# A change to a kernel

A Trainium2 kernel in raw Bass for eight cores. Each change is traced through the code before it is run; then its result is given, and at the end why.

## The kernel

This version passes the check below. Parts that the changes do not touch are left out, as marked.

~~~python
import math
from contextlib import ExitStack
import concourse.bass as bass
from concourse import mybir
F32 = mybir.dt.float32
F32R = mybir.dt.float32r
F16 = mybir.dt.float16
I32 = mybir.dt.int32
ALU = mybir.AluOpType
ACT = mybir.ActivationFunctionType
AX = mybir.AxisListType
CORES = 8
P = 128
CHUNK = 512
LN_EPS = 1e-5
RMS_EPS = 1e-6
TOP_K = 6
GUESS_SCALE = -0.5 * math.log(2.0) / 2 ** 23
GUESS_BIAS = 0.5 * math.log(2.0) * (127 - 0.043)
def xattn_moe_program(nc, x, ctx_t, w_kqv, gate_t, w_moe, eye, out):
    N, D = x.shape
    _, KT, M = ctx_t.shape
    E = gate_t.shape[2]
    UNITS = w_moe.shape[0]
    CHUNKS = UNITS // 3
    FE = CHUNKS * CHUNK // E
    FT = CHUNK // P
    H = 32
    HD = D // H
    HV = HD + 1
    MT = [(r, min(P, M - r)) for r in range(0, M, P)]
    MTS = len(MT)
    PAIRS = H // 2
    GH = 4
    HG = H // GH
    STEP = [(g, t) for t in range(2) for g in range(2)] + [(2, 0), (2, 1)] + [(g, 2) for g in range(3)]
    STEP += [(g, t) for g in range(3, HG) for t in range(MTS)]
    STEPS = len(STEP)
    LAST_STEP = [STEP.index((g, MTS - 1)) for g in range(HG)]
    SB, PR = 3, 5
    OUT_GROUPS = [range(0, 4), range(4, 6), range(6, 7), range(7, HG)]
    ITEMS = [("k", 0), ("q", 0), ("k", 1), ("k", 2)]
    ROWS = [N if kind == "q" else MT[t][1] for kind, t in ITEMS]
    CASES = [(0, 0), (0, 1), (1, 0)]
    RAW, RAW_LATER = 7, 2
    RAW_ALL = RAW + RAW_LATER
    FIRST_LATER = 10
    SLOT_ORDER = [2, 3, 0, 1, 4, 5]
    SLOTS = len(SLOT_ORDER)
    SLOT_K, SLOT_V = 0, 1
    HI_ON_DVE = (0, 1, 2)
    assert D == KT * P == CHUNK and MTS == 3 and UNITS * CHUNK == 3 * E * FE and FT == KT and 4 * GH * HV <= CHUNK
    order = []
    for j in range(CHUNKS):
        order += [(j, 0), (j, 1)] + ([(j - 1, 2)] if j else [])
    order.append((CHUNKS - 1, 2))
    unit_at = {unit: u for u, unit in enumerate(order)}
    with ExitStack() as ctx:
        def sem(name):
            return ctx.enter_context(nc.semaphore(name))
        def tensors(stack):
            return (lambda name, shape, dt=F32: stack.enter_context(nc.sbuf_tensor(name, shape, dt)),
                    lambda name, shape, dt=F32: stack.enter_context(nc.psum_tensor(name, shape, dt)))
        sb, _ = tensors(ctx)
        id32 = sb("id32", [P, P])
# ... lines 66 to 78 left out
        carrier = sb("carrier", [1, 1])
        raw = [sb(f"raw{i}", [P, KT, CHUNK]) for i in range(RAW)]
        parts = [[sb(f"w_hi{i}", [P, KT, CHUNK], F32R), sb(f"w_lo{i}", [P, KT, CHUNK], F32R)] for i in range(3)]
        staging = ExitStack()
        sb, _ = tensors(staging)
        w_k, w_q, w_v = [sb(f"w_{n}", [P, KT, D]) for n in "kqv"]
        staging.close()
        sb, _ = tensors(ctx)
        parts.append([sb("w_hi3", [P, KT, CHUNK], F32R), sb("w_lo3", [P, KT, CHUNK], F32R)])
        probs = [sb(f"probs{i}", [P, GH * N]) for i in range(PR)]
        lg, pexp, cw, rest = sb("lg", [N, E]), sb("pexp", [N, E]), sb("cw", [N, E]), sb("rest", [N, E + 2])
        proj_base, proj = nc.sbuf_base, ExitStack()
        sb, _ = tensors(proj)
        c_t = sb("c_t", [P, KT, M])
        c_parts = [sb("c_hi", [P, KT, M], F32R), sb("c_lo", [P, KT, M], F32R)]
        q_stack = sb("q_stack", [N, H, 4, HD], F16)
# ... lines 95 to 103 left out
        sb, _ = tensors(ctx)
        parts += [[sb(f"w_hi{i}", [P, KT, CHUNK], F32R), sb(f"w_lo{i}", [P, KT, CHUNK], F32R)] for i in (4, 5)]
        att = ExitStack()
        sb, ps = tensors(att)
        sb("proj_left", [P, (proj_base + proj_bytes - nc.sbuf_base + 3) // 4])
        k_t = sb("k_t", [P, PAIRS, M], F16)
        q_blk = sb("q_blk", [P, PAIRS, 2 * N], F16)
        v_ext = sb("v_ext", [P, MTS, H * HV])
        o_inv = sb("o_inv", [N, H])
        kq_bank = ps("kq_bank", [P, 4, 512])
        tr_bank = [ps(f"tr_bank{i}", [P, 8 * P], F16) for i in range(2)]
        v_bank = ps("v_bank", [P, 2, 512])
        att.close()
        banks = ExitStack()
        _, ps = tensors(banks)
        s_bank = ps("s_bank", [P, SB, 512])
        o_last = ps("o_last", [P, 512])
        ps("tr_left", [P, 512])
        o_bank = ps("o_bank", [P, 3, 512])
        banks.close()
        sb, ps = tensors(ctx)
        raw += [sb(f"raw{i}", [P, KT, CHUNK]) for i in range(RAW, RAW_ALL)]
        a_parts = [[sb(f"a_hi{i}", [P, FT, N], F32R), sb(f"a_lo{i}", [P, FT, N], F32R)] for i in range(2)]
        silu_g = [sb(f"silu_g{i}", [N, CHUNK]) for i in range(2)]
        act = [sb(f"act{i}", [N, CHUNK]) for i in range(2)]
        tail = ExitStack()
        _, ps = tensors(tail)
        ps("later_g_bank", [P, 2, 512])
        ht_bank = ps("ht_bank", [P, 2, 512])
        tail.close()
        _, ps = tensors(ctx)
# ... lines 135 to 143 left out
        consts, id16_made, table_loaded = sem("consts"), sem("id16_made"), sem("table_loaded")
        bn_x, var_x, rstd_x, xn_made = sem("bn_x"), sem("var_x"), sem("rstd_x"), sem("xn_made")
        xt_done, xt_made = sem("xt_done"), sem("xt_made")
        kq_done, v_done = sem("kq_done"), sem("v_done")
        c_hi_made, c_lo_made, wk_hi_made, wk_lo_made = sem("c_hi_made"), sem("c_lo_made"), sem("wk_hi_made"), sem("wk_lo_made")
        wv_hi_made, wv_lo_made = sem("wv_hi_made"), sem("wv_lo_made")
        warm_made, sq_made, sums_made = sem("warm_made"), sem("sq_made"), sem("sums_made")
        guess_made, newton = sem("guess_made"), sem("newton")
        rinv_made, kn_made, p_hi_made, p_lo_made = sem("rinv_made"), sem("kn_made"), sem("p_hi_made"), sem("p_lo_made")
        tr_done, k_doubled = sem("tr_done"), sem("k_doubled")
        evacuated = [sem(f"evacuated{r}") for r in range(2)]
        v_copied, scores_done, probs_made, pv_done = sem("v_copied"), sem("scores_done"), sem("probs_made"), sem("pv_done")
        o_inv_made, o_normed, x1_made = sem("o_inv_made"), sem("o_normed"), sem("x1_made")
        bn_h, var_h, rstd_h, hn_made = sem("bn_h"), sem("var_h"), sem("rstd_h"), sem("hn_made")
        ht_done, ht_made, h_hi_made, h_lo_made = sem("ht_done"), sem("ht_made"), sem("h_hi_made"), sem("h_lo_made")
        lg_done, lg_made, negm_made, pexp_made = sem("lg_done"), sem("lg_made"), sem("negm_made"), sem("pexp_made")
        gate_step, rest_made, cw_made = sem("gate_step"), sem("rest_made"), sem("cw_made")
        hi_made, hi_made_dve, lo_made = sem("hi_made"), sem("hi_made_dve"), sem("lo_made")
        g_done, u_done, d_done = sem("g_done"), sem("u_done"), sem("d_done")
        silu_made, act_made = sem("silu_made"), sem("act_made")
        at_done, a_hi_made, a_lo_made = sem("at_done"), sem("a_hi_made"), sem("a_lo_made")
        y_done, y_made, out_written = sem("y_done"), sem("y_made"), sem("out_written")
        block = ctx.enter_context(nc.Block())
        def wait(eng, semaphore, value):
            if value > 0:
                eng.wait_ge(semaphore, value)
        def carry_wait():
            nc.vector.memset(carrier[:, :], 0.0)
        def raw_index(u):
            if u < FIRST_LATER:
                return u % RAW
            n = (u - FIRST_LATER) % RAW_ALL
            return RAW + n if n < RAW_LATER else (FIRST_LATER + n - RAW_LATER) % RAW
        def raw_before(u):
            return max((n for n in range(u) if raw_index(n) == raw_index(u)), default=None)
        def wait_raw(eng, u):
            eng.wait_ge(raw_in[raw_index(u)], 16 * sum(raw_index(n) == raw_index(u) for n in range(u + 1)))
        def part(u, which):
            return parts[SLOT_ORDER[u % SLOTS]][which]
        def slot_free(eng, u):
            if u >= SLOTS:
                j, which = order[u - SLOTS]
                eng.wait_ge((g_done, u_done, d_done)[which], j + 1)
            elif SLOT_ORDER[u] in (SLOT_K, 3):
                eng.wait_ge(kq_done, len(ITEMS))
            elif SLOT_ORDER[u] == SLOT_V:
                eng.wait_ge(v_done, MTS)
            elif SLOT_ORDER[u] in (4, 5):
                eng.wait_ge(v_done, MTS)
                eng.wait_ge(tr_done, 2 * len(ITEMS))
        def turned(p, r):
            rows, src = ROWS[p], tr_bank[r][:, :].rearrange("p (a t) -> p a t", a=8)
            pairs = slice(8 * r, 8 * r + 8)
            if ITEMS[p][0] == "k":
                r0 = MT[ITEMS[p][1]][0]
                return [(k_t[:, pairs, r0:r0 + rows], src[:, :, 0:rows])]
            return [(q_blk[64 * h:64 * h + 64, pairs, h * N:(h + 1) * N], src[64 * h:64 * h + 64, :, 0:N]) for h in range(2)]
        def v_product(t):
            bank = v_bank[:, t, :] if t < 2 else kq_bank[:, len(ITEMS) - 1, :]
            return bank[0:MT[t][1], :]
        def out_group(g):
            return [g in groups for groups in OUT_GROUPS].index(True)
        def o_sums(b):
            return (o_bank[0:N, 1, :], o_bank[0:N, 2, :], o_bank[0:N, 0, :], o_last[0:N, :])[b]
        def hi_count(u):
            return sum((n in HI_ON_DVE) == (u in HI_ON_DVE) for n in range(u + 1))
        def last_y(i):
            return (lg_bank[0:N, 0:D // 2], g_bank[0:N, CHUNKS % 2, 0:D // 2])[i]
        def segments(j):
            cuts = sorted({0, CHUNK} | {e * FE - j * CHUNK for e in range(E) if 0 < e * FE - j * CHUNK < CHUNK})
            return [(a, b, (j * CHUNK + a) // FE) for a, b in zip(cuts, cuts[1:])]
        @block.sync
        def _(sp):
            for k in range(KT):
                sp.dma_start(c_t[:, k, :], ctx_t[:, k, :]).then_inc(c_in[k], 16)
                sp.dma_start(w_k[:, k, :], w_kqv[0][:, k, :]).then_inc(wk_in[k], 16)
                if k == 0:
                    sp.dma_start(x_in_sb[:, :], x).then_inc(x_in, 16)
                    sp.dma_start(id32[:, :], eye).then_inc(eye_in, 16)
            for k in range(KT):
                sp.dma_start(w_q[:, k, :], w_kqv[1][:, k, :]).then_inc(wq_in[k], 16)
            for i in range(2):
                ks = slice(i * KT // 2, (i + 1) * KT // 2)
                sp.dma_start(w_v[:, ks, :], w_kqv[2][:, ks, :]).then_inc(wv_in[i], 16)
            sp.dma_start(gate_w[:, :, :], gate_t).then_inc(gate_in, 16)
            for u, (j, which) in enumerate(order):
                i, before = raw_index(u), raw_before(u)
                if before is not None:
                    sp.wait_ge(lo_made, before + 1)
                elif i >= RAW:
                    sp.wait_ge(scores_done, STEPS)
                sp.dma_start(raw[i][:, :, :], w_moe[3 * j + which]).then_inc(raw_in[i], 16)
            for i in range(2):
                cols = slice(i * D // 2, (i + 1) * D // 2)
                sp.wait_ge(y_made, i + 1)
                sp.dma_start(out[:, cols], x1[:, cols]).then_inc(out_written, 16)
            sp.wait_ge(out_written, 2 * 16)
        @block.gpsimd
        def _(pool):
            nc.gpsimd.memset(minus_half[:, :], -0.5).then_inc(consts, 1)
            nc.gpsimd.memset(guess_bias[:, :], GUESS_BIAS).then_inc(consts, 1)
            nc.gpsimd.memset(ms[:, :, :], 1.0).then_inc(consts, 1)
            for i in range(2):
                nc.gpsimd.memset(sq[i][:, :, HD:HV], RMS_EPS).then_inc(consts, 1)
            pool.wait_ge(consts, 2)
            def layer_scale(rstd_b, var_made, scale_made):
                pool.wait_ge(var_made, 1)
                nc.gpsimd.tensor_tensor(rstd_b[:, 1:2], rstd_b[:, 0:1], minus_half[0:N, 0:1], ALU.pow).then_inc(scale_made, 1)
            layer_scale(rstd_xb, var_x, rstd_x)
            nc.gpsimd.memset(q_blk[:, :, :], 0.0).then_inc(consts, 1)
            nc.gpsimd.memset(v_ext[:, :, 0:H * HV].rearrange("p t (h v) -> p t h v", v=HV)[:, :, :, HD:HV], 1.0).then_inc(consts, 1)
            nc.gpsimd.memset(sc_ext[:, E:E + 1], -1.0).then_inc(consts, 1)
            nc.gpsimd.memset(sc_ext[:, E + 1:E + 2], -2.0).then_inc(consts, 1)
            nc.gpsimd.memset(top_s[:, TOP_K:TOP_K + 1], -1.0).then_inc(consts, 1)
            nc.gpsimd.memset(top_s[:, TOP_K + 1:8], -2.0).then_inc(consts, 1)
            for p in range(len(ITEMS)):
                v, y, done = ms[:, p, :], guess[:, p, :], 7 * p
                pool.wait_ge(guess_made, p + 1)
                wait(pool, rinv_made, p)
                for k in range(2):
                    nc.gpsimd.tensor_tensor(nt[0][:, :], v, y, ALU.mult).then_inc(newton, 1)
                    pool.wait_ge(newton, done + 4 * k + 1)
                    nc.gpsimd.tensor_tensor(nt[1][:, :], nt[0][:, :], y, ALU.mult).then_inc(newton, 1)
                    pool.wait_ge(newton, done + 4 * k + 2)
                    nc.gpsimd.tensor_scalar(nt[0][:, :], nt[1][:, :], -0.5, 1.5, ALU.mult, ALU.add).then_inc(newton, 1)
                    pool.wait_ge(newton, done + 4 * k + 3)
                    if k == 0:
                        nc.gpsimd.tensor_tensor(nt[2][:, :], nt[0][:, :], y, ALU.mult).then_inc(newton, 1)
                        pool.wait_ge(newton, done + 4)
                        y = nt[2][:, :]
                    else:
                        nc.gpsimd.tensor_tensor(rinv[:, p, :], nt[0][:, :], y, ALU.mult).then_inc(rinv_made, 1)
            layer_scale(rstd_hb, var_h, rstd_h)
        CONSTS_SQ, CONSTS_Q, CONSTS_V, CONSTS_TOP = 5, 6, 7, 11
        @block.scalar
        def _(sc):
            sc.wait_ge(consts, 2)
            nc.scalar.activation(neg_m[:, :], guess_bias[0:N, :], ACT.Exp).then_inc(table_loaded, 1)
            sc.wait_ge(table_loaded, 1)
            def split_hi(u):
                wait_raw(sc, u)
                slot_free(sc, u)
                nc.scalar.activation(part(u, 0)[:, :, :], raw[raw_index(u)][:, :, :], ACT.Copy).then_inc(hi_made, 1)
            def squares(p):
                rows = ROWS[p]
                sc.wait_ge(kq_done, p + 1)
                wait(sc, sums_made, p - 1)
                if p == 0:
                    sc.wait_ge(consts, CONSTS_SQ)
                nc.scalar.activation(sq[p % 2][0:rows, :, 0:HD], kq_bank[0:rows, p, :].rearrange("p (h d) -> p h d", d=HD),
                                     ACT.Square, scale=float(HD) ** -0.5).then_inc(sq_made, 1)
            def rsqrt_guess(p):
                sc.wait_ge(sums_made, p + 1)
                nc.scalar.activation(guess[:, p, :], ms[:, p, :].bitcast(I32), ACT.Exp, scale=GUESS_SCALE,
                                     bias=guess_bias[:, :]).then_inc(guess_made, 1)
            def part_hi(p):
                rows, q = ROWS[p], ITEMS[p][0] == "q"
                sc.wait_ge(kn_made, p + 1)
                src = kn[p % 2][0:rows, :].rearrange("p (h d) -> p h d", d=HD)
                if q:
                    dst, src = q_stack[:, :, 0:2, :], src.unsqueeze(2).broadcast_to([rows, H, 2, HD])
                else:
                    if ITEMS[p][1] == 2:
                        sc.wait_ge(tr_done, 2)
                    dst = k_stack[ITEMS[p][1] % 2][0:rows, :, 0, :]
                nc.scalar.activation(dst, src, ACT.Copy).then_inc(p_hi_made, 1)
            def evacuate(p, r):
                sc.wait_ge(tr_done, 2 * p + r + 1)
                for dst, src in turned(p, r):
                    last = nc.scalar.activation(dst, src, ACT.Copy)
                last.then_inc(evacuated[r], 1)
            def copy_v(t):
                rows = MT[t][1]
                sc.wait_ge(v_done, t + 1)
                nc.scalar.activation(v_ext[0:rows, t, 0:H * HV].rearrange("p (h v) -> p h v", v=HV)[:, :, 0:HD], v_product(t).rearrange("p (h d) -> p h d", d=HD),
                                     ACT.Copy).then_inc(v_copied, 1)
            def exps(s):
                rows = MT[STEP[s][1]][1]
                sc.wait_ge(scores_done, s + 1)
                if s == 0:
                    sc.wait_ge(wv_lo_made, 2)
                wait(sc, pv_done, s - PR + 1)
                nc.scalar.activation(probs[s % PR][0:rows, :], s_bank[0:rows, s % SB, 0:GH * N], ACT.Exp,
                                     scale=float(HD) ** -0.5).then_inc(probs_made, 1)
            def context_hi(i):
                ks = slice(i * KT // 2, (i + 1) * KT // 2)
                for k in range(i * KT // 2, (i + 1) * KT // 2):
                    sc.wait_ge(c_in[k], 16)
                nc.scalar.activation(c_parts[0][:, ks, :], c_t[:, ks, :], ACT.Copy).then_inc(c_hi_made, 1)
            def value_weights_hi(i):
                ks = slice(i * KT // 2, (i + 1) * KT // 2)
                sc.wait_ge(wv_in[i], 16)
                nc.scalar.activation(parts[SLOT_V][0][:, ks, :], w_v[:, ks, :], ACT.Copy).then_inc(wv_hi_made, 1)
            def key_weights_hi(i):
                ks = slice(i * KT // 2, (i + 1) * KT // 2)
                for k in range(i * KT // 2, (i + 1) * KT // 2):
                    sc.wait_ge(wk_in[k], 16)
                nc.scalar.activation(parts[SLOT_K][0][:, ks, :], w_k[:, ks, :], ACT.Copy).then_inc(wk_hi_made, 1)
            for i in range(2):
                context_hi(i)
# ... lines 344 to 358 left out
            part_hi(2)
            sc.wait_ge(consts, CONSTS_Q)
            evacuate(1, 1)
            copy_v(0)
            exps(0)
            part_hi(3)
            exps(1)
            copy_v(1)
            evacuate(2, 1)
            for s in range(2, STEPS):
                exps(s)
                if s == 7:
                    copy_v(2)
            split_hi(3)
            for i in range(2):
                sc.wait_ge(ht_done, i + 1)
                ks = slice(i * KT // 2, (i + 1) * KT // 2)
                nc.scalar.activation(h_parts[0][:, ks, :].rearrange("p k t -> p (k t)"), ht_bank[:, i, 0:KT // 2 * N],
                                     ACT.Copy).then_inc(h_hi_made, 1)
            for i in range(2):
                ks = slice(i * KT // 2, (i + 1) * KT // 2)
                sc.wait_ge(h_lo_made, i + 1)
                nc.scalar.activation(ht[:, ks, :].rearrange("p k t -> p (k t)"), ht_bank[:, i, 0:KT // 2 * N], ACT.Copy).then_inc(ht_made, 1)
            split_hi(4)
            sc.wait_ge(negm_made, 1)
            nc.scalar.activation(pexp[:, :], lg[:, :], ACT.Exp, bias=neg_m[:, :], accum_out=pinv[:, 0:1]).then_inc(pexp_made, 1)
            def act_hi(j):
                sc.wait_ge(at_done, j + 1)
                if j >= 2:
                    sc.wait_ge(d_done, j - 1)
                nc.scalar.activation(a_parts[j % 2][0][:, :, :].rearrange("p k t -> p (k t)"), at_bank[:, j % 2, 0:FT * N],
                                     ACT.Copy).then_inc(a_hi_made, 1)
            sc.wait_ge(rstd_h, 1)
            ahead = 5
            for j in range(CHUNKS):
                if j > 0:
                    act_hi(j - 1)
                sc.wait_ge(g_done, j + 1)
                wait(sc, act_made, j - 1)
                nc.scalar.activation(silu_g[j % 2][:, :], g_bank[0:N, j % 2, :], ACT.Silu, scale=rstd_hb[:, 1:2]).then_inc(silu_made, 1)
                mine = range(ahead, min(ahead + (3 if j > 0 else 2), UNITS))
# ... lines 400 to 404 left out
        def _(dve):
            def split_hi(u):
                wait_raw(dve, u)
                slot_free(dve, u)
                nc.vector.tensor_copy(part(u, 0)[:, :, :], raw[raw_index(u)][:, :, :]).then_inc(hi_made_dve, 1)
            def split_lo(u):
                dve.wait_ge(hi_made_dve if u in HI_ON_DVE else hi_made, hi_count(u))
                nc.vector.tensor_tensor(part(u, 1)[:, :, :], raw[raw_index(u)][:, :, :], part(u, 0)[:, :, :].bitcast(F32),
                                        ALU.subtract).then_inc(lo_made, 1)
            def sums(p):
                rows = ROWS[p]
                dve.wait_ge(sq_made, p + 1)
                if p == 0:
                    dve.wait_ge(consts, CONSTS_SQ)
                nc.vector.tensor_reduce(ms[0:rows, p, :], sq[p % 2][0:rows, :, :], AX.X, ALU.add).then_inc(sums_made, 1)
            def normed(p):
                rows = ROWS[p]
                dve.wait_ge(rinv_made, p + 1)
                wait(dve, p_hi_made, p - 1)
                wait(dve, p_lo_made, p - 1)
                nc.vector.tensor_tensor(kn[p % 2][0:rows, :].rearrange("p (h d) -> p h d", d=HD),
                                        kq_bank[0:rows, p, :].rearrange("p (h d) -> p h d", d=HD),
                                        rinv[0:rows, p, :].unsqueeze(2).broadcast_to([rows, H, HD]), ALU.mult).then_inc(kn_made, 1)
            def part_lo(p):
                rows, q = ROWS[p], ITEMS[p][0] == "q"
# ... lines 430 to 442 left out
            def evacuate(p, r):
                dve.wait_ge(tr_done, 2 * p + r + 1)
                for dst, src in turned(p, r):
                    last = nc.vector.tensor_copy(dst, src)
                last.then_inc(evacuated[r], 1)
            def outputs(b):
                groups = OUT_GROUPS[b]
                heads = slice(groups[0] * GH, (groups[-1] + 1) * GH)
                cols = slice(heads.start * HD, heads.stop * HD)
                dve.wait_ge(pv_done, LAST_STEP[groups[-1]] + 1)
                acc = o_sums(b)[:, 0:(heads.stop - heads.start) * HV].rearrange("p (h v) -> p h v", v=HV)
                nc.vector.reciprocal(o_inv[:, heads].unsqueeze(2), acc[:, :, HD:HV]).then_inc(o_inv_made, 1)
                dve.wait_ge(o_inv_made, b + 1)
                nc.vector.tensor_tensor(x1[:, cols].rearrange("p (h d) -> p h d", d=HD), acc[:, :, 0:HD],
                                        o_inv[:, heads].unsqueeze(2).broadcast_to([N, len(groups) * GH, HD]), ALU.mult).then_inc(o_normed, 1)
                dve.wait_ge(o_normed, b + 1)
                nc.vector.tensor_tensor(x1[:, cols], x1[:, cols], x_in_sb[:, cols], ALU.add).then_inc(x1_made, 1)
                dve.wait_ge(x1_made, b + 1)
                nc.vector.bn_stats(stats_h[:, b, :], x1[:, cols]).then_inc(bn_h, 1)
            def context_lo(i):
                ks = slice(i * KT // 2, (i + 1) * KT // 2)
                dve.wait_ge(c_hi_made, i + 1)
                nc.vector.tensor_tensor(c_parts[1][:, ks, :], c_t[:, ks, :], c_parts[0][:, ks, :].bitcast(F32),
                                        ALU.subtract).then_inc(c_lo_made, 1)
            def key_weights_lo(i):
                ks = slice(i * KT // 2, (i + 1) * KT // 2)
                dve.wait_ge(wk_hi_made, i + 1)
                nc.vector.tensor_tensor(parts[SLOT_K][1][:, ks, :], w_k[:, ks, :], parts[SLOT_K][0][:, ks, :].bitcast(F32),
                                        ALU.subtract).then_inc(wk_lo_made, 1)
            def value_weights_lo(i):
                ks = slice(i * KT // 2, (i + 1) * KT // 2)
                dve.wait_ge(wv_hi_made, i + 1)
                nc.vector.tensor_tensor(parts[SLOT_V][1][:, ks, :], w_v[:, ks, :], parts[SLOT_V][0][:, ks, :].bitcast(F32),
                                        ALU.subtract).then_inc(wv_lo_made, 1)
# ... lines 477 to 488 left out
            dve.wait_ge(eye_in, 16)
            nc.vector.tensor_copy(id16[:, :], id32[:, :]).then_inc(id16_made, 1)
            for i in range(2):
                context_lo(i)
                key_weights_lo(i)
                if i == 0:
                    dve.wait_ge(xt_done, 1)
                    nc.vector.tensor_copy(xt[:, :, :].rearrange("p k t -> p (k t)"), v_bank[:, 0, 0:KT * N]).then_inc(xt_made, 1)
            sums(0)
            sums(1)
# ... lines 499 to 506 left out
            normed(2)
            dve.wait_ge(consts, CONSTS_Q)
            evacuate(1, 0)
            part_lo(2)
# ... lines 511 to 521 left out
            for b in range(len(OUT_GROUPS)):
                outputs(b)
            dve.wait_ge(bn_h, len(OUT_GROUPS))
            carry_wait()
            nc.vector.bn_aggr(mv_h[:, :], stats_h[:, :, :].rearrange("p b s -> p (b s)")).then_inc(bn_h, 1)
            dve.wait_ge(bn_h, len(OUT_GROUPS) + 1)
            for i in range(2):
                cols = slice(i * D // 2, (i + 1) * D // 2)
# ... lines 530 to 541 left out
            carry_wait()
            nc.vector.max(top_l[:, :], lg[:, :]).then_inc(gate_step, 1)
            dve.wait_ge(gate_step, 1)
            nc.vector.tensor_scalar(neg_m[:, :], top_l[:, 0:1], -1.0, None, ALU.mult).then_inc(negm_made, 1)
            dve.wait_ge(pexp_made, 1)
            nc.vector.reciprocal(pinv[:, 1:2], pinv[:, 0:1]).then_inc(gate_step, 1)
            dve.wait_ge(gate_step, 2)
            dve.wait_ge(consts, CONSTS_TOP)
            nc.vector.tensor_scalar(sc_ext[:, 0:E], pexp[:, :], pinv[:, 1:2], None, ALU.mult).then_inc(gate_step, 1)
            dve.wait_ge(gate_step, 3)
            carry_wait()
            nc.vector.max(top_l[:, :], sc_ext[:, 0:E]).then_inc(gate_step, 1)
            dve.wait_ge(gate_step, 4)
            nc.vector.tensor_copy(top_s[:, 0:TOP_K], top_l[:, 0:TOP_K]).then_inc(gate_step, 1)
# ... lines 556 to 563 left out
            def act_lo(j):
                dve.wait_ge(a_hi_made, j + 1)
                a = a_parts[j % 2]
                nc.vector.tensor_tensor(a[1][:, :, :].rearrange("p k t -> p (k t)"), at_bank[:, j % 2, 0:FT * N],
                                        a[0][:, :, :].bitcast(F32).rearrange("p k t -> p (k t)"), ALU.subtract).then_inc(a_lo_made, 1)
            ahead = 4
            for j in range(CHUNKS):
# ... lines 571 to 578 left out
                dve.wait_ge(u_done, j + 1)
                wait(dve, at_done, j - 1)
                for a, b, e in segments(j):
                    last = nc.vector.scalar_tensor_tensor(act[j % 2][:, a:b], u_bank[0:N, j % 2, a:b], cw[:, e:e + 1],
# ... lines 583 to 588 left out
            nc.vector.tensor_tensor(x1[:, :], x1[:, :], y_bank[0:N, :], ALU.add).then_inc(x1_made, 1)
            dve.wait_ge(x1_made, len(OUT_GROUPS) + 1)
            for i in range(2):
                cols = slice(i * D // 2, (i + 1) * D // 2)
# ... lines 593 to 595 left out
        def _(pe):
            def project_q():
                pe.wait_ge(xt_made, 1)
                for k in range(KT):
                    pe.wait_ge(wq_in[k], 16)
                    last = nc.tensor.matmul(kq_bank[0:N, 1, :], xt[:, k, :], w_q[:, k, :], start=(k == 0), stop=(k == KT - 1))
                last.then_inc(kq_done, 1)
            def project_k(p, ks=range(KT)):
                r0, rows = MT[ITEMS[p][1]]
                for k in ks:
# ... lines 606 to 611 left out
                    else:
                        pe.wait_ge(c_lo_made, i + 1)
                        pe.wait_ge(wk_lo_made, i + 1)
                        for n, (a, b) in enumerate(CASES):
                            last = nc.tensor.matmul(kq_bank[0:rows, p, :], c_parts[a][:, k, r0:r0 + rows], parts[SLOT_K][b][:, k, :],
                                                    start=(k == 0 and n == 0), stop=(k == KT - 1 and n == 2))
                if ks[-1] == KT - 1:
                    last.then_inc(kq_done, 1)
            def project_v(t, ks=range(KT)):
                r0, rows = MT[t]
                if t == 2:
                    pe.wait_ge(kn_made, len(ITEMS))
                for k in ks:
                    pe.wait_ge(wv_lo_made, 2 * k // KT + 1)
                    for n, (a, b) in enumerate(CASES):
                        last = nc.tensor.matmul(v_product(t), c_parts[a][:, k, r0:r0 + rows], parts[SLOT_V][b][:, k, :],
                                                start=(k == 0 and n == 0), stop=(k == KT - 1 and n == 2))
                if ks[-1] == KT - 1:
                    last.then_inc(v_done, 1)
            def stack_transposes(p):
                rows = ROWS[p]
                if ITEMS[p][0] == "q":
                    pe.wait_ge(p_lo_made, p + 1)
                else:
                    pe.wait_ge(k_doubled, ITEMS[p][1] + 1)
                for r in range(2):
                    wait(pe, evacuated[r], p)
                    for a in range(8):
                        h = 2 * (8 * r + a)
                        stack = q_stack if ITEMS[p][0] == "q" else k_stack[ITEMS[p][1] % 2]
                        pair = stack[0:rows, h:h + 2, :, :].rearrange("p h s d -> p (h s d)")
                        last = nc.tensor.transpose(tr_bank[r][:, a * P:a * P + rows], pair, id16[0:rows, 0:rows])
                    last.then_inc(tr_done, 1)
            def scores(s):
                g, t = STEP[s]
                r0, rows = MT[t]
                if s < SB:
                    pe.wait_ge(kn_made, s + 1)
                if g == 0:
                    for r in range(2):
                        pe.wait_ge(evacuated[r], t + 2)
                wait(pe, probs_made, s - SB + 1)
                for a in range(GH // 2):
                    pair = GH // 2 * g + a
                    last = nc.tensor.matmul(s_bank[0:rows, s % SB, a * 2 * N:(a + 1) * 2 * N], k_t[:, pair, r0:r0 + rows],
                                            q_blk[:, pair, :], start=True, stop=True)
                last.then_inc(scores_done, 1)
            def values(s):
                g, t = STEP[s]
                rows = MT[t][1]
                b = out_group(g)
                first = OUT_GROUPS[b][0]
                pe.wait_ge(probs_made, s + 1)
                if g < 2:
                    pe.wait_ge(v_copied, max(t, g) + 1)
                for i in range(GH):
                    col, at = (g * GH + i) * HV, ((g - first) * GH + i) * HV
                    last = nc.tensor.matmul(o_sums(b)[:, at:at + HV], probs[s % PR][0:rows, i * N:(i + 1) * N],
                                            v_ext[0:rows, t, col:col + HV], start=((g, t, i) == (first, 0, 0)),
                                            stop=(t == MTS - 1), skip_group_check=True)
                last.then_inc(pv_done, 1)
            def keep_warm(n):
                pe.wait_ge(warm_made, 1)
                for _ in range(n):
                    nc.tensor.matmul(at_bank[:, 1, :], warm[:, 0:P], warm[:, :], start=True, stop=True)
            keep_warm(7)
            project_k(0, range(2))
            pe.wait_ge(xn_made, 1)
# ... lines 680 to 688 left out
            stack_transposes(0)
            project_v(0)
            stack_transposes(1)
            project_v(1, range(KT - 1))
            pe.wait_ge(consts, CONSTS_V)
            scores(0)
            scores(1)
            project_v(1, range(KT - 1, KT))
            stack_transposes(2)
            project_v(2, range(KT // 2))
            for s in (2, 3, 4):
                scores(s)
            stack_transposes(3)
            scores(5)
            values(0)
            values(1)
            project_v(2, range(KT // 2, KT - 1))
            scores(6)
            scores(7)
            project_v(2, range(KT - 1, KT))
            values(2)
            values(3)
            scores(8)
            values(4)
            values(5)
            scores(9)
            scores(10)
            values(6)
            scores(11)
            for s in range(7, STEPS):
                values(s)
                if 11 < s + SB < STEPS:
                    scores(s + SB)
            pe.wait_ge(o_normed, 2)
            keep_warm(8)
            for i in range(2):
                pe.wait_ge(hn_made, i + 1)
                for n in range(KT // 2):
                    k = i * KT // 2 + n
                    last = nc.tensor.transpose(ht_bank[:, i, n * N:(n + 1) * N], xhat[:, k * P:(k + 1) * P], id32[0:N, 0:N])
                last.then_inc(ht_done, 1)
            def gate_logits():
                pe.wait_ge(ht_made, 2)
                pe.wait_ge(gate_in, 16)
                for k in range(KT):
                    last = nc.tensor.matmul(lg_bank[0:N, 0:E], ht[:, k, :], gate_w[:, k, :], start=(k == 0), stop=(k == KT - 1))
                last.then_inc(lg_done, 1)
            def hidden(j, which, bank, done):
                u = unit_at[(j, which)]
                pe.wait_ge(lo_made, u + 1)
# ... lines 739 to 751 left out
            def act_transposes(j):
                pe.wait_ge(act_made, j + 1)
                wait(pe, a_lo_made, j - 1)
                for f in range(FT):
                    last = nc.tensor.transpose(at_bank[:, j % 2, f * N:(f + 1) * N], act[j % 2][:, f * P:(f + 1) * P], id32[0:N, 0:N])
                last.then_inc(at_done, 1)
            def down(j, fs=range(FT)):
                u = unit_at[(j, 2)]
                pe.wait_ge(lo_made, u + 1)
                pe.wait_ge(a_lo_made, j + 1)
                for f in fs:
                    for n, (a, b) in enumerate(CASES):
                        last = nc.tensor.matmul(y_bank[0:N, :], a_parts[j % 2][a][:, f, :], part(u, b)[:, f, :],
                                                start=(j == 0 and f == 0 and n == 0), stop=(j == CHUNKS - 2 and f == FT - 1 and n == 2))
                if fs[-1] == FT - 1:
                    last.then_inc(d_done, 1)
            pe.wait_ge(probs_made, STEPS)
            for j in range(CHUNKS):
                wait(pe, silu_made, j - 1)
                hidden(j, 0, g_bank, g_done)
                if j > 0:
                    act_transposes(j - 1)
                wait(pe, act_made, j - 1)
                hidden(j, 1, u_bank, u_done)
                if 0 < j < CHUNKS - 1:
# ... lines 777 to 790 left out
def kernel(x, ctx_2048, L0_xattn_Wq, L0_xattn_Wk, L0_xattn_Wv, L0_ffn_gate_w, L0_ffn_w_gate, L0_ffn_w_up, L0_ffn_w_down):
# ... lines 792 to 794 left out
    B, N, D = x.shape
    M = ctx_2048.shape[1]
    E, F, _ = L0_ffn_w_gate.shape
    KT, CHUNKS = D // P, E * F // CHUNK
    def k_major(w):
        return np.asarray(w).T.reshape(KT, P, -1).transpose(1, 0, 2)
# ... lines 801 to 803 left out
    def hidden_major(w):
        return np.asarray(w).reshape(CHUNKS, CHUNK, KT, P).transpose(0, 3, 2, 1)
# ... lines 806 to 812 left out
    aps = [nc.dram_tensor(name, a.shape, mybir.dt.from_np(a.dtype), kind="ExternalInput").ap() for name, a in ins[0].items()]
    out = nc.dram_tensor("out", (N, D), F32, kind="ExternalOutput").ap()
# ... lines 815 to 818 left out
~~~

## The check

Each version is built for the chip and then run in the instruction-level simulator with its race detector on. The run must end, and the outputs must be finite and agree with the reference within bounds. A version can fail by a data race, a semaphore race, a deadlock, NaN or inf, wrong values, a read of memory that it has not written, or a refusal by the build. The simulator fills memory that was never written with NaN and refuses most reads of bytes that still belong to an earlier tile. The race detector takes semaphore waits and drains, with what follows from them, as order. Queue order serves between TensorE's matmuls and transposes, except in the row-tile case below; on another engine it does not order a compute instruction's write after an earlier compute instruction's read, whatever the distance. It also counts as data races, when nothing orders them, two engines on one PSUM bank and 32-partition quadrant, reads included; two matmuls from different row tiles of one tiling mode into one bank and quadrant; and two Pool instructions in which different Q7 cores both read or both write the same 16 partitions, the cores being counted from each operand's start partition. A wait on an engine's compute instruction covers its earlier compute instructions. Most reads of SBUF or PSUM bytes last written under another tensor's name are refused, padding included.

## Change 1, to the kernel above

~~~diff
--- before.py
+++ after.py
@@ -32,13 +32,15 @@
     MTS = len(MT)
     PAIRS = H // 2
     GH = 4
+    QUAD = 32
     HG = H // GH
-    STEP = [(g, t) for t in range(2) for g in range(2)] + [(2, 0), (2, 1)] + [(g, 2) for g in range(3)]
-    STEP += [(g, t) for g in range(3, HG) for t in range(MTS)]
+    PAIR = 2
+    STEP = [((g, g + 1), t) for t in range(MTS) for g in (0, 2)]
+    STEP += [((g, g + 1), t) for g in (4, 6) for t in range(MTS)]
     STEPS = len(STEP)
-    LAST_STEP = [STEP.index((g, MTS - 1)) for g in range(HG)]
-    SB, PR = 3, 5
-    OUT_GROUPS = [range(0, 4), range(4, 6), range(6, 7), range(7, HG)]
+    OUT_GROUPS = [range(0, 4), range(4, 6), range(6, 8)]
+    LAST_STEP = [max(s for s, (gs, _) in enumerate(STEP) if gs[0] in groups) for groups in OUT_GROUPS]
+    SB, PR, OUTS = 2, 2, len(OUT_GROUPS)
     ITEMS = [("k", 0), ("q", 0), ("k", 1), ("k", 2)]
     ROWS = [N if kind == "q" else MT[t][1] for kind, t in ITEMS]
     CASES = [(0, 0), (0, 1), (1, 0)]
@@ -49,7 +51,7 @@
     SLOTS = len(SLOT_ORDER)
     SLOT_K, SLOT_V = 0, 1
     HI_ON_DVE = (0, 1, 2)
-    assert D == KT * P == CHUNK and MTS == 3 and UNITS * CHUNK == 3 * E * FE and FT == KT and 4 * GH * HV <= CHUNK
+    assert D == KT * P == CHUNK and MTS == 3 and UNITS * CHUNK == 3 * E * FE and FT == KT and GH * QUAD == P and HV <= QUAD
     order = []
     for j in range(CHUNKS):
         order += [(j, 0), (j, 1)] + ([(j - 1, 2)] if j else [])
@@ -85,7 +87,8 @@
         staging.close()
         sb, _ = tensors(ctx)
         parts.append([sb("w_hi3", [P, KT, CHUNK], F32R), sb("w_lo3", [P, KT, CHUNK], F32R)])
-        probs = [sb(f"probs{i}", [P, GH * N]) for i in range(PR)]
+        probs = [sb(f"probs{i}", [P, PAIR, GH * N]) for i in range(PR)]
+        o_t = sb("o_t", [P, 4, N])
         lg, pexp, cw, rest = sb("lg", [N, E]), sb("pexp", [N, E]), sb("cw", [N, E]), sb("rest", [N, E + 2])
         proj_base, proj = nc.sbuf_base, ExitStack()
         sb, _ = tensors(proj)
@@ -108,7 +111,7 @@
         sb("proj_left", [P, (proj_base + proj_bytes - nc.sbuf_base + 3) // 4])
         k_t = sb("k_t", [P, PAIRS, M], F16)
         q_blk = sb("q_blk", [P, PAIRS, 2 * N], F16)
-        v_ext = sb("v_ext", [P, MTS, H * HV])
+        v_ext = sb("v_ext", [P, MTS, H * HV + QUAD - HV])
         o_inv = sb("o_inv", [N, H])
         kq_bank = ps("kq_bank", [P, 4, 512])
         tr_bank = [ps(f"tr_bank{i}", [P, 8 * P], F16) for i in range(2)]
@@ -116,10 +119,8 @@
         att.close()
         banks = ExitStack()
         _, ps = tensors(banks)
-        s_bank = ps("s_bank", [P, SB, 512])
-        o_last = ps("o_last", [P, 512])
-        ps("tr_left", [P, 512])
-        o_bank = ps("o_bank", [P, 3, 512])
+        s_bank = ps("s_bank", [P, SB * PAIR, 512])
+        acc_bank = ps("acc_bank", [P, 4, 512])
         banks.close()
         sb, ps = tensors(ctx)
         raw += [sb(f"raw{i}", [P, KT, CHUNK]) for i in range(RAW, RAW_ALL)]
@@ -153,6 +154,7 @@
         tr_done, k_doubled = sem("tr_done"), sem("k_doubled")
         evacuated = [sem(f"evacuated{r}") for r in range(2)]
         v_copied, scores_done, probs_made, pv_done = sem("v_copied"), sem("scores_done"), sem("probs_made"), sem("pv_done")
+        acc_copied, o_done = sem("acc_copied"), sem("o_done")
         o_inv_made, o_normed, x1_made = sem("o_inv_made"), sem("o_normed"), sem("x1_made")
         bn_h, var_h, rstd_h, hn_made = sem("bn_h"), sem("var_h"), sem("rstd_h"), sem("hn_made")
         ht_done, ht_made, h_hi_made, h_lo_made = sem("ht_done"), sem("ht_made"), sem("h_hi_made"), sem("h_lo_made")
@@ -199,12 +201,12 @@
                 return [(k_t[:, pairs, r0:r0 + rows], src[:, :, 0:rows])]
             return [(q_blk[64 * h:64 * h + 64, pairs, h * N:(h + 1) * N], src[64 * h:64 * h + 64, :, 0:N]) for h in range(2)]
         def v_product(t):
-            bank = v_bank[:, t, :] if t < 2 else kq_bank[:, len(ITEMS) - 1, :]
-            return bank[0:MT[t][1], :]
-        def out_group(g):
-            return [g in groups for groups in OUT_GROUPS].index(True)
-        def o_sums(b):
-            return (o_bank[0:N, 1, :], o_bank[0:N, 2, :], o_bank[0:N, 0, :], o_last[0:N, :])[b]
+            return v_bank[0:MT[t][1], min(t, 1), :]
+        def sums_of(g):
+            b = [g in groups for groups in OUT_GROUPS].index(True)
+            return acc_bank[:, (2, 3, 1)[b], :], (g - OUT_GROUPS[b][0]) * N
+        def turned_sums(b):
+            return acc_bank[0:N, (0, 2, 0)[b], 0:len(OUT_GROUPS[b]) * P]
         def hi_count(u):
             return sum((n in HI_ON_DVE) == (u in HI_ON_DVE) for n in range(u + 1))
         def last_y(i):
@@ -252,6 +254,7 @@
             layer_scale(rstd_xb, var_x, rstd_x)
             nc.gpsimd.memset(q_blk[:, :, :], 0.0).then_inc(consts, 1)
             nc.gpsimd.memset(v_ext[:, :, 0:H * HV].rearrange("p t (h v) -> p t h v", v=HV)[:, :, :, HD:HV], 1.0).then_inc(consts, 1)
+            nc.gpsimd.memset(v_ext[:, :, H * HV:], 0.0).then_inc(consts, 1)
             nc.gpsimd.memset(sc_ext[:, E:E + 1], -1.0).then_inc(consts, 1)
             nc.gpsimd.memset(sc_ext[:, E + 1:E + 2], -2.0).then_inc(consts, 1)
             nc.gpsimd.memset(top_s[:, TOP_K:TOP_K + 1], -1.0).then_inc(consts, 1)
@@ -274,7 +277,7 @@
                     else:
                         nc.gpsimd.tensor_tensor(rinv[:, p, :], nt[0][:, :], y, ALU.mult).then_inc(rinv_made, 1)
             layer_scale(rstd_hb, var_h, rstd_h)
-        CONSTS_SQ, CONSTS_Q, CONSTS_V, CONSTS_TOP = 5, 6, 7, 11
+        CONSTS_SQ, CONSTS_Q, CONSTS_V, CONSTS_TOP = 5, 6, 8, 12
         @block.scalar
         def _(sc):
             sc.wait_ge(consts, 2)
@@ -318,13 +321,19 @@
                 nc.scalar.activation(v_ext[0:rows, t, 0:H * HV].rearrange("p (h v) -> p h v", v=HV)[:, :, 0:HD], v_product(t).rearrange("p (h d) -> p h d", d=HD),
                                      ACT.Copy).then_inc(v_copied, 1)
             def exps(s):
-                rows = MT[STEP[s][1]][1]
+                rows, at = MT[STEP[s][1]][1], s % SB * PAIR
                 sc.wait_ge(scores_done, s + 1)
                 if s == 0:
                     sc.wait_ge(wv_lo_made, 2)
                 wait(sc, pv_done, s - PR + 1)
-                nc.scalar.activation(probs[s % PR][0:rows, :], s_bank[0:rows, s % SB, 0:GH * N], ACT.Exp,
+                nc.scalar.activation(probs[s % PR][0:rows, :, :], s_bank[0:rows, at:at + PAIR, 0:GH * N], ACT.Exp,
                                      scale=float(HD) ** -0.5).then_inc(probs_made, 1)
+            def copy_acc(b):
+                sc.wait_ge(pv_done, LAST_STEP[b] + 1)
+                wait(sc, o_done, b)
+                groups = OUT_GROUPS[b]
+                nc.scalar.activation(o_t[:, 0:len(groups), :].rearrange("p g t -> p (g t)"),
+                                     sums_of(groups[0])[0][:, 0:len(groups) * N], ACT.Copy).then_inc(acc_copied, 1)
             def context_hi(i):
                 ks = slice(i * KT // 2, (i + 1) * KT // 2)
                 for k in range(i * KT // 2, (i + 1) * KT // 2):
@@ -362,13 +371,16 @@
             copy_v(0)
             exps(0)
             part_hi(3)
-            exps(1)
             copy_v(1)
             evacuate(2, 1)
-            for s in range(2, STEPS):
+            for s in range(1, STEPS):
                 exps(s)
-                if s == 7:
+                if s == 2:
                     copy_v(2)
+                for b in range(OUTS - 1):
+                    if s == LAST_STEP[b] + 2:
+                        copy_acc(b)
+            copy_acc(OUTS - 1)
             split_hi(3)
             for i in range(2):
                 sc.wait_ge(ht_done, i + 1)
@@ -449,8 +461,8 @@
                 groups = OUT_GROUPS[b]
                 heads = slice(groups[0] * GH, (groups[-1] + 1) * GH)
                 cols = slice(heads.start * HD, heads.stop * HD)
-                dve.wait_ge(pv_done, LAST_STEP[groups[-1]] + 1)
-                acc = o_sums(b)[:, 0:(heads.stop - heads.start) * HV].rearrange("p (h v) -> p h v", v=HV)
+                dve.wait_ge(o_done, b + 1)
+                acc = turned_sums(b).rearrange("p (h v) -> p h v", v=QUAD)
                 nc.vector.reciprocal(o_inv[:, heads].unsqueeze(2), acc[:, :, HD:HV]).then_inc(o_inv_made, 1)
                 dve.wait_ge(o_inv_made, b + 1)
                 nc.vector.tensor_tensor(x1[:, cols].rearrange("p (h d) -> p h d", d=HD), acc[:, :, 0:HD],
@@ -620,7 +632,7 @@
             def project_v(t, ks=range(KT)):
                 r0, rows = MT[t]
                 if t == 2:
-                    pe.wait_ge(kn_made, len(ITEMS))
+                    pe.wait_ge(v_copied, 2)
                 for k in ks:
                     pe.wait_ge(wv_lo_made, 2 * k // KT + 1)
                     for n, (a, b) in enumerate(CASES):
@@ -643,33 +655,46 @@
                         last = nc.tensor.transpose(tr_bank[r][:, a * P:a * P + rows], pair, id16[0:rows, 0:rows])
                     last.then_inc(tr_done, 1)
             def scores(s):
-                g, t = STEP[s]
+                gs, t = STEP[s]
                 r0, rows = MT[t]
                 if s < SB:
-                    pe.wait_ge(kn_made, s + 1)
-                if g == 0:
+                    pe.wait_ge(kn_made, PAIR * (s + 1))
+                if gs[0] == 0:
                     for r in range(2):
                         pe.wait_ge(evacuated[r], t + 2)
                 wait(pe, probs_made, s - SB + 1)
-                for a in range(GH // 2):
-                    pair = GH // 2 * g + a
-                    last = nc.tensor.matmul(s_bank[0:rows, s % SB, a * 2 * N:(a + 1) * 2 * N], k_t[:, pair, r0:r0 + rows],
-                                            q_blk[:, pair, :], start=True, stop=True)
+                for n, g in enumerate(gs):
+                    for a in range(GH // 2):
+                        pair = GH // 2 * g + a
+                        last = nc.tensor.matmul(s_bank[0:rows, s % SB * PAIR + n, a * 2 * N:(a + 1) * 2 * N], k_t[:, pair, r0:r0 + rows],
+                                                q_blk[:, pair, :], start=True, stop=True)
                 last.then_inc(scores_done, 1)
             def values(s):
-                g, t = STEP[s]
+                gs, t = STEP[s]
                 rows = MT[t][1]
-                b = out_group(g)
-                first = OUT_GROUPS[b][0]
                 pe.wait_ge(probs_made, s + 1)
-                if g < 2:
-                    pe.wait_ge(v_copied, max(t, g) + 1)
-                for i in range(GH):
-                    col, at = (g * GH + i) * HV, ((g - first) * GH + i) * HV
-                    last = nc.tensor.matmul(o_sums(b)[:, at:at + HV], probs[s % PR][0:rows, i * N:(i + 1) * N],
-                                            v_ext[0:rows, t, col:col + HV], start=((g, t, i) == (first, 0, 0)),
-                                            stop=(t == MTS - 1), skip_group_check=True)
+                if gs[0] < 4:
+                    pe.wait_ge(v_copied, t + 1)
+                if s == LAST_STEP[0] + 1:
+                    pe.wait_ge(v_copied, MTS)
+                if s == LAST_STEP[1] + 1:
+                    pe.wait_ge(evacuated[1], len(ITEMS))
+                for n, g in enumerate(gs):
+                    bank, at = sums_of(g)
+                    for i in range(GH):
+                        col = (g * GH + i) * HV
+                        last = nc.tensor.matmul(bank[i * QUAD:(i + 1) * QUAD, at:at + N], v_ext[0:rows, t, col:col + QUAD],
+                                                probs[s % PR][0:rows, n, i * N:(i + 1) * N], start=(at == 0 and t == 0),
+                                                stop=(t == MTS - 1), skip_group_check=True)
                 last.then_inc(pv_done, 1)
+            def turn(b):
+                pe.wait_ge(acc_copied, b + 1)
+                wait(pe, o_normed, b - 1)
+                if b == 0:
+                    pe.wait_ge(evacuated[0], len(ITEMS))
+                for n in range(len(OUT_GROUPS[b])):
+                    last = nc.tensor.transpose(turned_sums(b)[:, n * P:(n + 1) * P], o_t[:, n, :], id32[:, :])
+                last.then_inc(o_done, 1)
             def keep_warm(n):
                 pe.wait_ge(warm_made, 1)
                 for _ in range(n):
@@ -692,34 +717,22 @@
             project_v(1, range(KT - 1))
             pe.wait_ge(consts, CONSTS_V)
             scores(0)
-            scores(1)
             project_v(1, range(KT - 1, KT))
             stack_transposes(2)
+            scores(1)
             project_v(2, range(KT // 2))
-            for s in (2, 3, 4):
-                scores(s)
             stack_transposes(3)
-            scores(5)
+            scores(2)
             values(0)
-            values(1)
-            project_v(2, range(KT // 2, KT - 1))
-            scores(6)
-            scores(7)
-            project_v(2, range(KT - 1, KT))
-            values(2)
-            values(3)
-            scores(8)
-            values(4)
-            values(5)
-            scores(9)
-            scores(10)
-            values(6)
-            scores(11)
-            for s in range(7, STEPS):
+            project_v(2, range(KT // 2, KT))
+            for s in range(1, STEPS):
+                if s + SB < STEPS:
+                    scores(s + SB)
                 values(s)
-                if 11 < s + SB < STEPS:
-                    scores(s + SB)
-            pe.wait_ge(o_normed, 2)
+                for b in range(OUTS - 1):
+                    if s == LAST_STEP[b] + 2:
+                        turn(b)
+            turn(OUTS - 1)
             keep_warm(8)
             for i in range(2):
                 pe.wait_ge(hn_made, i + 1)
~~~

### Trace

1. Hunks in order.
 - Constants: QUAD=32, PAIR=2, a new 12-step STEP, LAST_STEP per output block, three OUT_GROUPS, SB=PR=2.
 - Assert.
 - SBUF: `probs` is 2 × [P,2,GH*N], `o_t` is new, `v_ext` gains 15 columns.
 - PSUM: `s_bank` 4 banks, `acc_bank` 4 banks.
 - Semaphores `acc_copied` and `o_done`.
 - `v_product`, `sums_of`, `turned_sums`.
 - Pool: a pad memset; CONSTS_V=8, CONSTS_TOP=12.
 - ACT: `exps` over two banks, `copy_acc`, new order.
 - DVE: `outputs` waits `o_done`.
 - PE: `project_v` wait, `scores`, `values`, `turn`, new order; `pe.wait_ge(o_normed, 2)` removed.

2. Shapes. `q_stack` gives 4*HD=64 in `turned`, so HD=16, D=512, HV=17 and KT=4. The assert holds: 4*32=128 and 17<=32. STEP is (01,0),(23,0),(01,1),(23,1),(01,2),(23,2),(45,0..2),(67,0..2): 12 steps. LAST_STEP is [5,8,11].

3. PSUM map. `kq_bank` is banks 0-3, `tr_bank` 4 and 5, `v_bank` 6 and 7. The new `s_bank` is 0-3 and `acc_bank` 4-7. Sums: b0 in 6, b1 in 7, b2 in 5. Turned: b0 in 4, b1 in 6, b2 in 4. All eight banks are used and none is exceeded.

4. SBUF. `probs` was 5*16N=80N bytes. Now it is 64N, and `o_t` is 16N: again 80N, so `lg` and everything after keeps its address. `v_ext` grows 3*15*4=180 bytes, shifting only `o_inv`. The total cannot be formed from the printed lines. Does `probs` over `w_v` race? `exps(0)` still has `sc.wait_ge(wv_lo_made, 2)`, and `exps(1)` and `copy_acc` come later on the same queue, behind that wait. The later raw buffers wait for all scores, hence for the readers of `k_t` and `q_blk`; `v_ext` starts where it did before relative to them. No tensor is laid over `o_inv`.

5. Pool counts: 2 constants, `ms` 3, `sq` 5, `q_blk` 6, ones 7, pad 8, `sc_ext` 10, `top_s` 12. This matches CONSTS_V=8 and CONSTS_TOP=12. The last head reads columns 527 to 558; `v_ext` has 544+15=559 columns, and the pad memset writes 544..558 under that name.

6. Scores against the old `kq_bank` readers. `scores(0)` writes banks 0 and 1 after `kn_made` 2; `scores(1)` writes 2 and 3 after 4. Each `kn_made` follows the squares through `sq_made`, `sums_made`, `guess_made` and `rinv_made`, so ACT's reads are covered too. For s>=2, `wait(pe, probs_made, s - SB + 1)` gives 1 at s=2 and 10 at s=11, so the last reader of those banks is done. Key readiness: s=0, 2, 4 wait both `evacuated` at 2, 3, 4; steps with groups 2,3 and up follow them.

7. `exps`: reads [rows,2,4N], two banks in one ACT instruction. The Trainium skill's errata page allows one instruction to read several PSUM banks. `probs` reuse waits `pv_done` s-1: at s=2 that is `values(0)`, at s=11 it is 10, `values(9)`. Closed.

8. Accumulation in `values`. Output is partitions 32i to 32i+31, columns `at` to `at+N`. At step 0, group 0 issues a start in each of four quadrants; group 1 at column N has no start. Does the start for i=1 wipe quadrant 0's bits? The Trainium skill's PSUM page limits a start to the bank × quadrants the matmul writes, so it does not. Group 1, then groups 2 and 3 in step 1, find clear bits and overwrite; t=1 and t=2 add. Block 1 starts at step 6 and block 2 at step 9 the same way. K starts at partition 0 for every matmul, so row tiles do not differ. The output starts 0/32/64/96 are legal column tiles.

9. Content of the rows. Rows 0-15 of a quadrant are the head's values, 16 the sum, 17-31 the next head's columns or the pad, all finite. `turn` makes [N,128] per group, and `acc` splits (h v) with v=32, head = group*4+i. The `HD:HV` column is the sum. `o_t` is fully written for the groups that are turned.

10. Banks of the sums. Bank 6: `values(0)` waits `v_copied` 1, so `copy_v(0)` has read. Bank 7: `project_v(2)` now shares it with product 1 and has `pe.wait_ge(v_copied, 2)`; `values(6)` waits `v_copied` 3. Bank 5: `values(9)` waits `evacuated[1]` 4. Bank 4: `turn(0)` waits `evacuated[0]` 4. `turn(1)` overwrites bank 6 after `acc_copied` 2, past `copy_acc(0)`. `turn(2)` overwrites bank 4 after `o_normed` 1, past both DVE reads of block 0. `o_t` reuse has `wait(sc, o_done, b)`.

11. Removed `pe.wait_ge(o_normed, 2)` before `keep_warm(8)`, which writes `at_bank[:, 1, :]`. Its declaration is left out. Could it hit bank 6 (still read by `outputs(1)`) or bank 4 (block 2's result)? In the passing version, `o_sums` put b0 in bank 6, b1 in 7, b2 in 5, b3 in 3. A wait for exactly two outputs suggests bank 7, since bank 6 would need only one and bank 5 three. Bank 7 is now b1's sums, whose reader `copy_acc(1)` is covered by `acc_copied` 2 in `turn(1)`. This is inferred, not printed. Everything PE writes afterwards comes behind `hn_made`, after all outputs.

12. Deadlock, early part. PE: `scores(0)`, rest of `project_v(1)` (`v_done` 2), `stack_transposes(2)`, `scores(1)`, half of `project_v(2)`, `stack_transposes(3)`, `scores(2)`, `values(0)`. ACT: `copy_v(0)`, `exps(0)`, `part_hi(3)`, `copy_v(1)`, `evacuate(2,1)`, `exps(1)`, `exps(2)`, `copy_v(2)`. `copy_v(1)` needs `v_done` 2, already issued; `evacuate(2,1)` needs `tr_done` 6, issued before `scores(1)`. `stack_transposes(3)` needs three evacuations and `k_doubled` 3, which come from ACT's evacuations, `part_hi(3)` and DVE work. `exps(2)` needs `pv_done` 1, and `copy_v(2)` needs the rest of `project_v(2)`, next on PE. `kn_made` 4 is awaited at the place the old `project_v(2)` wanted it. DVE lines here are partly hidden; `v_done` 3 now needs only three evacuations, where the old order passed `scores(6)` needing four.

13. Middle and end. PE s=4: `scores(6)` needs `probs_made` 5, `values(4)` needs `v_copied` 3, given before `exps(3)`. s=7: `turn(0)` needs `copy_acc(0)`, issued after `exps(7)`, whose `pv_done` 6 is already due. `copy_acc(1)` after `exps(10)` needs `pv_done` 9 and `o_done` 1, both before PE's s=9. `turn(1)` at s=10 follows. `copy_acc(2)` needs `pv_done` 12 and `o_done` 2; `turn(2)` needs `acc_copied` 3 and `o_normed` 1, which DVE gets from `o_done` 1. No cycle.

14. Output counts. `bn_h` and `x1_made` use `len(OUT_GROUPS)`=3; block widths are 256, 128, 128 columns, uneven before as well. The declaration of `stats_h` is left out; a fixed fourth slot would leave unwritten bytes in `bn_aggr`, but no printed line shows one.

15. No printed line yields a fault. The riskiest new access is the reuse of bank 6 by `turn(1)` with `keep_warm(8)` soon after; `pe.wait_ge(acc_copied, b + 1)` closes the first, and the inferred place of `at_bank` in bank 7 the second. The forecast is a pass, with the hidden declarations as residual risk.

Verdict before the run: it passes the check (chance of passing: 81 in 100).

### Result

The version passed the check. It also gave the right result on a Trainium2 chip.

## Why change 1 passed

A near version failed with a data race:

~~~text
RaceCondition: Single-core race (core 0)
WRITE(w_v) without proper synchronization with prior op READ(c_t) which is PE instruction #8, but this WRITE is only synchronized with PE instructions through #0. The current op is SDMA packets on HWDGE queue of SP (qSPDynamicHW) engines 0,1,2,3,4,5,6,7,8,9,10,11,12,13,14,15 (#15 on engine 0).
Prior Instruction I-799 :  PE Matmult wait:S[wk_in0]>=16 out=[dt.float32@kq_bank_set:[[2048, 128], [1, 512]]] in=[dt.float32@w_k_set:[[2048, 128], [1, 512]], dt.float32@c_t_set:[[1444, 128], [1, 128]]] start_tensor_calc=True stop_tensor_calc=False tile_size=(128, 128) tile_position=(0, 0) 
[cut]
~~~

From that version to this one:

~~~diff
--- before.py
+++ after.py
@@ -89,4 +89,5 @@
         parts.append([sb("w_hi3", [P, KT, CHUNK], F32R), sb("w_lo3", [P, KT, CHUNK], F32R)])
         probs = [sb(f"probs{i}", [P, PAIR, GH * N]) for i in range(PR)]
+        o_t = sb("o_t", [P, 4, N])
         lg, pexp, cw, rest = sb("lg", [N, E]), sb("pexp", [N, E]), sb("cw", [N, E]), sb("rest", [N, E + 2])
         proj_base, proj = nc.sbuf_base, ExitStack()
@@ -112,5 +113,4 @@
         q_blk = sb("q_blk", [P, PAIRS, 2 * N], F16)
         v_ext = sb("v_ext", [P, MTS, H * HV + QUAD - HV])
-        o_t = sb("o_t", [P, 4, N])
         o_inv = sb("o_inv", [N, H])
         kq_bank = ps("kq_bank", [P, 4, 512])
~~~

The change could most easily have broken in SBUF placement, not in the new attention order. `w_k`, `w_q` and `w_v` are staging tensors whose space is handed out again after `staging.close()`. Each takes 4*512*4 = 8192 bytes per partition. `w_hi3` and `w_lo3` cover the first 16384, so `w_v` lies under `probs` and what follows, and `c_t` must start beyond its end.

The old `probs` took 5*16N = 80N bytes; the new pair takes 2*2*16N = 64N. Declaring `o_t = sb("o_t", [P, 4, N])` directly after `probs` adds 16N, so `lg` and `c_t` keep their addresses.

The near version had `o_t` after `v_ext`, so `c_t` began 16N bytes lower. Its message names the pair: the DMA `WRITE(w_v)` against a PE matmul's `READ(c_t)` with `w_k`. The `w_v` loads on the sync queue wait for nothing, so only disjoint bytes keep them from the projection. The two listed versions differ only in that declaration. N is not printed, so the overlap rests on the message.

The deciding rule comes from code and message: unordered accesses, one of them a write, must not share bytes. The chip run also gave the right result.

The trace in hindsight. The forecast was right. Step 4 decided it: 80N before, 64N plus 16N after, so "everything after keeps its address". It tested `probs` over `w_v`, but did not name `c_t` against the `w_v` loads; the unchanged address covers that pair. Step 15 put the main risk in bank 6 rather than in the SBUF layout. Steps 11, 12 and 14 leaned on left-out lines: the place of `at_bank`, hidden DVE lines and the shape of `stats_h`. The pass settles that none of these fails in the check; the bank of `at_bank` remains inferred.

To carry over. When a change resizes a tensor laid over staging space, add up the bytes before the next tensor, and check that any unwaited load into the staging space still ends before tensors that are in use during the load.
